# A change to a kernel

A Trainium2 kernel in raw Bass. Each change is traced through the code before it is run; then its result is given, and at the end why.

## The inputs

The reference program's inputs, by name, type and shape:

~~~text
x: float32 [64, 128, 384]
adj: float32 [64, 128, 128]
L0_gnn_Wq: float32 [384, 384]
L0_gnn_Wk: float32 [384, 384]
L0_gnn_Wv: float32 [384, 384]
L0_gnn_bv: float32 [384]
L0_gnn_Wo: float32 [384, 384]
L0_gnn_bo: float32 [384]
L1_gnn_Wl: float32 [2, 384, 384]
L1_gnn_bl: float32 [2, 384]
L1_gnn_Ws: float32 [2, 384, 384]
L1_gnn_bs: float32 [2, 384]
L1_gnn_Wr: float32 [2, 384, 384]
L1_gnn_br: float32 [2, 384]
L1_gnn_ln_w: float32 [2, 384]
L1_gnn_ln_b: float32 [2, 384]
L2_gnn_W_left: float32 [2, 384, 384]
L2_gnn_W_right: float32 [2, 384, 384]
L2_gnn_W_lin: float32 [2, 384, 384]
L2_gnn_b_lin: float32 [2, 384]
L2_gnn_ln_a: float32 [2, 384]
L2_gnn_ln_b: float32 [2, 384]
L3_gnn_Wq: float32 [384, 384]
L3_gnn_bq: float32 [384]
L3_gnn_Wk: float32 [384, 384]
L3_gnn_bk: float32 [384]
L3_gnn_Wv: float32 [384, 384]
L3_gnn_bv: float32 [384]
L3_gnn_beta: float32 []
~~~

## The kernel

This version passes the check below. Parts that the changes do not touch are left out, as marked.

~~~python
from contextlib import ExitStack
import concourse.bass as bass
from concourse import mybir
F32 = mybir.dt.float32
F32R = mybir.dt.float32r
ALU = mybir.AluOpType
ACT = mybir.ActivationFunctionType
AX = mybir.AxisListType
P = 128
D = 384
C = D // P
G = 2
T = G * P
# ... lines 14 to 18 left out
class Signal:
    def __init__(self, sem, per, base):
        self.sem, self.per, self.base = sem, per, base
class Signals:
    START = 32
    def __init__(self, nc, ctx, pairs):
        self.nc, self.ctx, self.pairs = nc, ctx, pairs
        self.count, self.sems, self.open, self.fresh = {}, {}, [], []
    def sem(self, name, start):
        if name not in self.sems:
            self.sems[name] = self.ctx.enter_context(self.nc.semaphore(name))
            self.count[name] = start
            if start:
                self.fresh.append(self.sems[name])
        return self.sems[name]
    def __call__(self, name, per):
        sem = self.sem(name, self.START)
        self.open.append((name, per))
        return Signal(sem, per, self.count[name])
    def once(self, name, n):
# ... lines 39 to 51 stand in the diff
        self.open = []
def at(signal, k, j):
    return signal.base + signal.per * k + j
def dma_at(signal, k, parity):
    return signal.base + signal.per * (k - parity) + 2 * signal.per
class Split:
    def __init__(self, hi, lo):
        self.hi, self.lo = hi, lo
def product(nc, out, left, right, first=True, last=True):
    n = len(left)
    for c in range(n):
        (lh, ll), (rh, rl) = left[c], right[c]
        nc.tensor.matmul(out, lh, rh, start=first and c == 0, stop=False)
        nc.tensor.matmul(out, lh, rl, start=False, stop=False)
        ins = nc.tensor.matmul(out, ll, rh, start=False, stop=last and c == n - 1)
    return ins
def steps(engine, pairs):
    with engine.Fori(0, (pairs - 2) // 2) as i:
        for parity in range(2):
            yield 2 * i + parity, parity, True
    yield pairs - 2, 0, False
def late_steps(engine, pairs):
    with engine.Fori(0, (pairs - 4) // 2) as i:
        yield 2 * i + 1, 1
        yield 2 * i + 2, 0
# ... lines 77 to 122 stand in the diff
        return self.buffer[:, bass.ds(G * (k & (self.SLOTS - 1)), G), :]
    def graph(self, k, g):
        return self.buffer[:, bass.ds(G * (k & (self.SLOTS - 1)) + g, 1), :][:, 0, :]
    def wait_loaded(self, engine, k, parity):
        engine.wait_ge(self.loaded[parity].sem, dma_at(self.loaded[parity], k, parity))
    def load(self, sp, norm, k, parity):
        sp.wait_ge(self.stored[parity].sem, dma_at(self.stored[parity], k - self.SLOTS, parity))
        sp.sem_inc(self.core.unwatched.sem, 1)
        sp.wait_ge(norm.ready.sem, at(norm.ready, k - 1, 0))
# ... lines 132 to 143 stand in the diff
        self.xhat = ctx.enter_context(nc.sbuf_tensor(f"{tag}_xhat", [P, G, D], F32))
        self.stats = ctx.enter_context(nc.sbuf_tensor(f"{tag}_in_stats", [P, G, 6], F32))
        self.moments = ctx.enter_context(nc.sbuf_tensor(f"{tag}_in_moments", [P, G, 2], F32))
        self.log = ctx.enter_context(nc.sbuf_tensor(f"{tag}_in_log", [P, G], F32))
        self.rstd = ctx.enter_context(nc.sbuf_tensor(f"{tag}_in_rstd", [P, G], F32))
        self.stats_done = core.signals("in_stats_done", G)
        self.var_ready = core.signals("in_var_ready", G)
        self.log_done = core.signals("in_log_done", 1)
        self.rstd_ready = core.signals("in_rstd_ready", 1)
        self.ready = core.signals("xhat_ready", G)
    def dve_moments(self, dve, k, parity):
# ... lines 155 to 158 left out
        for g in range(G):
            dve.wait_ge(self.stats_done.sem, at(self.stats_done, k, g + 1))
            dve.sem_inc(self.core.unwatched.sem, 1)
# ... lines 162 to 169 left out
    def dve_xhat(self, dve, k):
        nc = self.nc
        dve.wait_ge(self.rstd_ready.sem, at(self.rstd_ready, k, 1))
# ... lines 173 to 179 stand in the diff
    tag = "l0" if is_first else "l3"
    with ExitStack() as ctx:
        def sb(name, shape, dt=F32):
            return ctx.enter_context(nc.sbuf_tensor(f"{tag}_{name}", shape, dt))
        bv = sb("bv", [P, D])
        consts = [(bv[:, :], core.dram[biases[0]].partition_broadcast(P))]
        if is_first:
            bo = sb("bo", [P, D])
            consts.append((bo[:, :], core.dram[biases[1]].partition_broadcast(P)))
        else:
            bqk_raw = sb("bqk_raw", [P, 2, C])
            bqk = sb("bqk", [P, 2, C])
            beta = sb("beta", [P, 1])
# ... lines 193 to 201 stand in the diff
        kT = sb("kT", [P, 2, C, T])
        v = sb("v", [P, 2, G, HEADS, HP])
# ... lines 204 to 214 left out
        if is_first:
            oT = Split(sb("oT_hi", [P, G, C, P], F32R), sb("oT_lo", [P, G, C, P], F32R))
            xb = sb("xb", [P, G, D])
        SO = ctx.enter_context(nc.psum_tensor(f"{tag}_SO", [P, R, BANK], F32))
        S = SO[:, :, 0:C * P].rearrange("p r (c k) -> p r c k", c=C)
        O = SO[:, :, C * P:C * P + C * HP].rearrange("p r (c e) -> p r c e", c=C)
        back = [ctx.enter_context(nc.psum_tensor(f"{tag}_back{j}", [P, BANK], F32)) for j in range(2)]
        front = [ctx.enter_context(nc.psum_tensor(f"{tag}_front{j}", [P, BANK], F32)) for j in range(2)]
        sig = core.signals
        FI = 4
        BI = 5 if is_first else 3
# ... lines 226 to 243 left out
        ones_set = core.signals.once("ones_set", 1)
        if is_first:
# ... lines 246 to 249 left out
        else:
            x_done = sig("x_done", G)
            bias_step = sig("bias_step", 2)
# ... lines 253 to 259 stand in the diff
            def load_adj(k, parity):
                sp.wait_ge(bias_ready.sem, at(bias_ready, k - 1, 0))
                sp.sem_inc(core.unwatched.sem, 1)
                sp.dma_start(adj[:, parity, :, :],
                             core.dram["adj"][bass.ds(G * k, G), :, :].rearrange("g p d -> p g d")
                             ).then_inc(adj_in[parity].sem, 16)
            def store(k, parity):
                if is_first:
                    for n in OUT:
                        sp.wait_ge(back_free[n % 2].sem, at(back_free[n % 2], k, n // 2 + 1))
                        sp.sem_inc(core.unwatched.sem, 1)
                else:
# ... lines 272 to 280 stand in the diff
                x.load(sp, norm, k + 2, parity)
                load_adj(k + 2, parity)
# ... lines 283 to 289 stand in the diff
                pe.wait_ge(front_free[n % 2].sem, at(front_free[n % 2], k, n // 2))
                return front[n % 2]
# ... lines 292 to 294 left out
            def transpose_h(k):
                pe.wait_ge(norm.ready.sem, at(norm.ready, k, G))
                for n, chunks in enumerate(((0, 1), (2,))):
                    slot = take_front(k, n)
                    for i, c in enumerate(chunks):
                        for g in range(G):
                            ins = nc.tensor.transpose(slot[:, i * T + g * P:i * T + (g + 1) * P],
                                                      norm.xhat[:, g, c * P:(c + 1) * P], core.ident[:, :])
                    ins.then_inc(front_full[n % 2].sem, 1)
            def project(k, which, o_c):
                w, n = weights[which], 2 + 2 * which + o_c // 2
                if o_c == 1:
                    slot = front[n % 2][:, T:2 * T]
                else:
                    if which == 0 and o_c == 0:
# ... lines 310 to 312 left out
                ins = product(nc, slot, [(w.hi[:, c, f], w.lo[:, c, f]) for c in range(C)],
                              [(hT.hi[:, c, :], hT.lo[:, c, :]) for c in range(C)])
                if o_c > 0:
                    ins.then_inc(front_full[n % 2].sem, 1)
            def values(k, g):
# ... lines 318 to 320 left out
                product(nc, slot[:, 0:D], [(hT.hi[:, c, t], hT.lo[:, c, t]) for c in range(C)],
                        [(wv.hi[:, c, :], wv.lo[:, c, :]) for c in range(C)]).then_inc(front_full[n % 2].sem, 1)
# ... lines 323 to 363 left out
            def project_out(k, g):
                wo = weights[3]
                pe.wait_ge(back_free[O_T[g] % 2].sem, at(back_free[O_T[g] % 2], k, O_T[g] // 2 + 1))
                n = OUT[g]
                slot = take_back(k, n)
                product(nc, slot[:, 0:D], [(oT.hi[:, g, c, :], oT.lo[:, g, c, :]) for c in range(C)],
# ... lines 370 to 377 stand in the diff
            scores(0, 0, 0, 0)
            for k, parity, more in steps(pe, NP):
# ... lines 380 to 387 left out
                if is_first:
# ... lines 389 to 440 left out
        def _(act):
            def high_h(k):
                for n, chunks in enumerate(((0, 1), (2,))):
                    act.wait_ge(front_full[n].sem, at(front_full[n], k, 1))
                    src = front[n][:, 0:len(chunks) * T].rearrange("p (c t) -> p c t", t=T)
                    nc.scalar.activation(hT.hi[:, chunks[0]:chunks[-1] + 1, :], src, ACT.Relu).then_inc(hi_ready.sem, 1)
            def copy_qk(k, parity, which, half):
                n = 2 + 2 * which + half
                dst = (qT, kT)[which]
                chunks = ((0, 1), (2,))[half]
                act.wait_ge(front_full[n % 2].sem, at(front_full[n % 2], k, n // 2 + 1))
                if is_first:
                    src = front[n % 2][:, 0:len(chunks) * T].rearrange("p (c t) -> p c t", t=T)
                    ins = nc.scalar.activation(dst[:, parity, chunks[0]:chunks[-1] + 1, :], src, ACT.Copy,
                                               scale=scale if which == 0 else 1.0)
                else:
                    for i, c in enumerate(chunks):
                        ins = nc.scalar.activation(dst[:, parity, c, :], front[n % 2][:, i * T:(i + 1) * T],
                                                   ACT.Identity, bias=bqk[:, which, c:c + 1],
                                                   scale=scale if which == 0 else 1.0)
# ... lines 461 to 467 left out
            def copy_probsT(k, g, c):
                n = PROBS_T[g][c]
                act.wait_ge(back_full[n % 2].sem, at(back_full[n % 2], k, n // 2 + 1))
                nc.scalar.activation(probsT[:, g, c].rearrange("p r k -> p (r k)"), back[n % 2][:, :],
                                     ACT.Copy).then_inc(back_free[n % 2].sem, 1)
            def high_o(k, g):
                n = O_T[g]
# ... lines 475 to 486 stand in the diff
                for half in range(2):
                    copy_qk(0, 0, which, half)
            high_h(1)
            for k, parity, more in steps(act, NP):
# ... lines 491 to 504 left out
                if more:
                    norm.act_rstd(act, k + 2)
                copy_probsT(k, 1, 2)
                if is_first:
                    high_o(k, 0)
                    high_o(k, 1)
                if more:
                    high_h(k + 2)
            k = NP - 1
# ... lines 514 to 522 left out
        def _(dve):
            def low_h(k):
                for n, chunks in enumerate(((0, 1), (2,))):
                    dve.wait_ge(hi_ready.sem, at(hi_ready, k, n + 1))
                    cs = slice(chunks[0], chunks[-1] + 1)
                    src = front[n][:, 0:len(chunks) * T].rearrange("p (c t) -> p c t", t=T)
                    nc.vector.scalar_tensor_tensor(out=hT.lo[:, cs, :], in0=src, scalar=0.0,
                                                   in1=hT.hi[:, cs, :].bitcast(F32), op0=ALU.max,
                                                   op1=ALU.subtract).then_inc(front_free[n].sem, 1)
# ... lines 532 to 555 left out
            def normalise(k, g):
# ... lines 557 to 561 left out
                if is_first:
# ... lines 563 to 571 left out
            def low_o(k, g):
                n = O_T[g]
                dve.wait_ge(oT_hi_ready.sem, at(oT_hi_ready, k, g + 1))
                nc.vector.tensor_tensor(oT.lo[:, g].rearrange("p c t -> p (c t)"), back[n % 2][:, 0:D],
                                        oT.hi[:, g].rearrange("p c t -> p (c t)").bitcast(F32), ALU.subtract
                                        ).then_inc(back_free[n % 2].sem, 1)
            def update_x(k, g):
                xg = x.graph(k, g)
                if is_first:
# ... lines 581 to 585 left out
                else:
                    dve.wait_ge(o_ready.sem, at(o_ready, k, g + 1))
                    nc.vector.tensor_tensor(xg, xg, o[:, g].rearrange("p c r e -> p (c r e)"), ALU.add
# ... lines 589 to 597 stand in the diff
            low_h(1)
            for k, parity, more in steps(dve, NP):
# ... lines 600 to 604 left out
                if is_first:
                    if more:
                        norm.dve_moments(dve, k + 2, parity)
# ... lines 608 to 611 left out
                    if more:
                        norm.dve_xhat(dve, k + 2)
# ... lines 614 to 617 left out
                    if more:
                        low_h(k + 2)
                else:
                    if more:
                        norm.dve_moments(dve, k + 2, parity)
# ... lines 623 to 642 left out
            if is_first:
                low_o(k, 1)
            update_x(k, 1)
        @block.gpsimd
        def _(pool):
            def add_bo(k, parity):
                x.wait_loaded(pool, k, parity)
                for g in range(G):
                    n = OUT[g]
                    pool.wait_ge(back_free[n % 2].sem, at(back_free[n % 2], k - 1, n // 2 + 1))
                    nc.gpsimd.tensor_tensor(xb[:, g, :], x.graph(k, g), bo[:, :],
                                            ALU.add).then_inc(xb_ready.sem, 1)
            def make_bias(k, parity):
                wait_in(pool, adj_in, k, parity)
                pool.wait_ge(s_taken.sem, at(s_taken, k - 1, 0))
                pool.sem_inc(core.unwatched.sem, 1)
                if is_first:
                    nc.gpsimd.tensor_scalar(bias[:, parity], adj[:, parity], 2.0, 0.0, ALU.mult, ALU.add
                                            ).then_inc(bias_ready.sem, 1)
                    return
                nc.gpsimd.tensor_scalar(bias[:, parity], adj[:, parity], 0.0, -9e15, ALU.is_le, ALU.mult
                                        ).then_inc(bias_step.sem, 1)
                nc.gpsimd.tensor_scalar(adj[:, parity], adj[:, parity], beta[:, 0:1], 0.0, ALU.mult, ALU.add
                                        ).then_inc(bias_step.sem, 1)
                pool.wait_ge(bias_step.sem, at(bias_step, k, 2))
# ... lines 668 to 673 stand in the diff
                if is_first:
                    add_bo(k, parity)
            if is_first:
                add_bo(NP - 1, 1)
    sig.end_phase()
class Stage:
    def __init__(self, nc, core, ctx, kind, index, weights, biases, norm):
        self.nc, self.core, self.kind, self.index, self.norm = nc, core, kind, index, norm
        self.weights, self.biases = weights, biases
        tag = f"{'first' if index == 0 else 'second'}"
        self.name = f"l{kind}_{tag}"
        sig = lambda n, per: core.signals(f"{tag}_{n}", per)
        def sb(name, shape, dt=F32):
            return ctx.enter_context(nc.sbuf_tensor(f"{self.name}_{name}", shape, dt))
        self.hT_f = sb("hT", [P, C, T])
        self.hT = Split(sb("hT_hi", [P, C, T], F32R), sb("hT_lo", [P, C, T], F32R))
# ... lines 690 to 726 left out
        self.ctx = ps("ctx")
# ... lines 728 to 766 left out
    def h_copied(self, engine, k):
        for slot in range(2):
            engine.wait_ge(self.free[slot].sem, at(self.free[slot], k, 1))
    def adj_loaded(self, engine, k, parity):
        engine.wait_ge(self.adj_in[parity].sem, dma_at(self.adj_in[parity], k, parity))
    def load_adj(self, sp, k, parity):
        sp.wait_ge(self.E_ready.sem, at(self.E_ready, k - 1, 0))
        sp.sem_inc(self.core.unwatched.sem, 1)
        sp.dma_start(self.adj[:, parity, :, :],
                     self.core.dram["adj"][bass.ds(G * k, G), :, :].rearrange("g p d -> p g d")
                     ).then_inc(self.adj_in[parity].sem, 16)
        if self.kind == 2:
            sp.dma_start(self.adjT[:, parity, :, :],
                         self.core.dram["adjT"][bass.ds(G * k, G), :, :].rearrange("g p d -> p g d")
                         ).then_inc(self.adj_in[parity].sem, 16)
    def pe_transpose_h(self, pe, k):
        nc = self.nc
        src, ready = self.source
# ... lines 785 to 792 left out
    def pe_linear(self, pe, k, w, g, n):
        slot = self.take(pe, k, n)
        t = slice(g * P, (g + 1) * P)
        product(self.nc, slot[:, 0:D], [(self.hT.hi[:, c, t], self.hT.lo[:, c, t]) for c in range(C)],
                [(w.hi[:, c, :], w.lo[:, c, :]) for c in range(C)]).then_inc(self.full[n % 2].sem, 1)
# ... lines 798 to 863 left out
    def act_h(self, act, k):
        nc = self.nc
        for n, chunks in enumerate(((0, 1), (2,))):
            act.wait_ge(self.full[n].sem, at(self.full[n], k, 1))
            for i, c in enumerate(chunks):
                src = self.ring[n][:, i * T:(i + 1) * T]
# ... lines 870 to 876 left out
        nc.scalar.activation(self.hT.hi[:, :, :], self.hT_f[:, :, :], ACT.Copy).then_inc(self.hi_ready.sem, 1)
# ... lines 878 to 892 left out
    def act_messages(self, act, k, side, half):
# ... lines 894 to 896 left out
        nc.scalar.activation(self.mT[:, side, chunks[0]:chunks[-1] + 1, :],
                             self.ring[n % 2][:, 0:len(chunks) * T].rearrange("p (c t) -> p c t", t=T),
                             ACT.Copy).then_inc(self.free[n % 2].sem, 1)
# ... lines 900 to 916 left out
    def dve_low_h(self, dve, k):
        dve.wait_ge(self.hi_ready.sem, at(self.hi_ready, k, 1))
        self.nc.vector.tensor_tensor(self.hT.lo[:, :, :], self.hT_f[:, :, :], self.hT.hi[:, :, :].bitcast(F32),
                                     ALU.subtract).then_inc(self.lo_ready.sem, 1)
# ... lines 921 to 949 left out
    def dve_side(self, dve, k, g, i):
        n = 2 + 3 * g + i
        dve.wait_ge(self.full[n % 2].sem, at(self.full[n % 2], k, n // 2 + 1))
        self.nc.vector.tensor_tensor((self.left, self.right)[i][:, g, :], self.ring[n % 2][:, 0:D],
                                     self.biases[i][:, :], ALU.add).then_inc(self.free[n % 2].sem, 1)
    def dve_triangles(self, dve, k):
        nc = self.nc
        dve.wait_ge(self.ET_full.sem, at(self.ET_full, k, 1))
        src = self.U[:, T:2 * T].rearrange("p (g i) -> p g i", g=G)[:, :, None, :].to_broadcast([P, G, 2, P])
        mask = self.core.triangles[:, None, :, :].to_broadcast([P, G, 2, P])
        nc.vector.tensor_tensor(self.ET[:, :, :, :], src, mask, ALU.mult).then_inc(self.ET_ready.sem, 1)
# ... lines 961 to 981 left out
    def dve_context(self, dve, k, g):
# ... lines 983 to 999 left out
        dve.sem_inc(self.core.unwatched.sem, 1)
        nc.vector.bn_aggr(self.moments[:, g, :], self.stats[:, g, :]).then_inc(self.var_ready.sem, 1)
    def dve_normalise(self, dve, k):
# ... lines 1003 to 1011 left out
        for g in range(G):
            nc.vector.tensor_scalar(self.t[:, g, :], self.c[:, g, :], self.moments[:, g, 0:1], self.rstd[:, g:g + 1],
                                    ALU.subtract, ALU.mult).then_inc(self.t_ready.sem, 1)
    def pool_self(self, pool, k):
        nc = self.nc
        pool.wait_ge(self.diag_ready.sem, at(self.diag_ready, k, 1))
        pool.sem_inc(self.core.unwatched.sem, 1)
# ... lines 1019 to 1027 left out
    def pool_w(self, pool, k, parity):
# ... lines 1029 to 1031 left out
        pool.sem_inc(self.core.unwatched.sem, 1)
        nc.gpsimd.affine_select(out=self.w[:, parity, :, 0, :], in_=self.adjT[:, parity], compare_op=ALU.is_ge, fill=0.0,
                                base=0, pattern=[[0, G], [-1, P]], channel_multiplier=1
                                ).then_inc(self.w_ready.sem, 1)
        nc.gpsimd.affine_select(out=self.w[:, parity, :, 1, :], in_=self.adj[:, parity], compare_op=ALU.is_gt, fill=0.0,
                                base=0, pattern=[[0, G], [1, P]], channel_multiplier=-1
                                ).then_inc(self.w_ready.sem, 1)
    def pool_final(self, pool, k):
# ... lines 1040 to 1042 left out
        x = self.x.pair(k)
# ... lines 1044 to 1049 left out
        pool.sem_inc(self.core.unwatched.sem, 1)
        nc.gpsimd.tensor_scalar(self.t[:, :, :], self.t[:, :, :], 0.0, 0.0, ALU.max, ALU.add
                                ).then_inc(self.final_link.sem, 1)
        pool.wait_ge(self.final_link.sem, at(self.final_link, k, 3))
# ... lines 1054 to 1060 stand in the diff
            return ctx.enter_context(nc.sbuf_tensor(f"g{kind}_{name}", shape, dt))
        biases = [[sb(b.format(j), [P, D]) for b in bias_names] for j in range(2)]
        gammaT, betaT = sb("gammaT", [P, C]), sb("betaT", [P, C])
        gamma, beta = sb("gamma", [P, D]), sb("beta", [P, D])
        dram = core.dram
        consts = [(biases[j][i][:, :], dram[b.format(j)].partition_broadcast(P))
                  for j in range(2) for i, b in enumerate(bias_names)]
# ... lines 1068 to 1075 stand in the diff
        A.source = (norm.xhat, norm.ready)
# ... lines 1077 to 1092 stand in the diff
                x.store(sp, k, parity)
            def load(k, parity):
                A.load_adj(sp, k, parity)
                x.load(sp, norm, k, parity)
                B.load_adj(sp, k, parity)
            load(2, 0)
            for k, parity in late_steps(sp, NP):
                load(k + 2, parity)
# ... lines 1101 to 1107 stand in the diff
                if kind == 1:
                    S.pe_linears(pe, k, 0, (0, 1, 2))
# ... lines 1110 to 1112 left out
                else:
# ... lines 1114 to 1116 left out
                    S.pe_linear(pe, k, S.weights[2], 0, 6)
                    S.pe_scores(pe, k)
                    S.pe_linear(pe, k, S.weights[2], 1, 7)
            def start(S, k):
                S.pe_transpose_h(pe, k)
# ... lines 1122 to 1133 stand in the diff
                    A.pe_linears(pe, k + 1, 0, (0, 1, 2))
                    B.pe_gram(pe, k)
                    A.pe_linears(pe, k + 1, 1, (0,))
# ... lines 1137 to 1152 left out
                else:
# ... lines 1154 to 1157 left out
                    A.pe_linear(pe, k + 1, A.weights[2], 0, 6)
# ... lines 1159 to 1163 left out
                    A.pe_linear(pe, k + 1, A.weights[2], 1, 7)
# ... lines 1165 to 1169 left out
                    B.pe_linear(pe, k, B.weights[2], 0, 6)
                    B.pe_linear(pe, k, B.weights[2], 1, 7)
# ... lines 1172 to 1175 left out
            start(B, NP - 1)
            solo(B, NP - 1)
            B.pe_context(pe, NP - 1, 0)
            B.pe_context(pe, NP - 1, 1)
        @block.scalar
        def _(act):
# ... lines 1182 to 1189 left out
                    S.act_exp_u(act, k)
            def start(S, k):
# ... lines 1192 to 1201 stand in the diff
                A.act_exps(act, k + 1)
                B.act_h(act, k)
# ... lines 1204 to 1206 left out
                if more:
                    norm.act_rstd(act, k + 2)
# ... lines 1209 to 1214 left out
            def body_2(k, more, late):
# ... lines 1216 to 1223 left out
                if more:
                    norm.act_rstd(act, k + 2)
# ... lines 1226 to 1237 left out
            else:
# ... lines 1239 to 1241 left out
                body_2(NP - 2, False, True)
                B.act_rstd(act, NP - 2)
            start(B, NP - 1)
            solo(B, NP - 1)
            B.act_rstd(act, NP - 1)
        @block.vector
        def _(dve):
# ... lines 1249 to 1260 left out
            def start(S, k):
                S.dve_low_h(dve, k)
                if kind == 1:
                    S.dve_shift(dve, k)
                    S.dve_side(dve, k, 0, 0)
            if kind == 2:
                for S in (A, B):
# ... lines 1268 to 1278 stand in the diff
            A.dve_context(dve, 0, 1)
            A.dve_normalise(dve, 0)
            if kind == 1:
                A.dve_side(dve, 1, 0, 0)
            def body_1(k, parity, more):
# ... lines 1284 to 1287 left out
                if more:
                    norm.dve_moments(dve, k + 2, parity)
# ... lines 1290 to 1293 left out
                if more:
                    norm.dve_xhat(dve, k + 2)
# ... lines 1296 to 1311 left out
            def body_2(k, parity, more, late):
# ... lines 1313 to 1320 left out
                if more:
                    norm.dve_xhat(dve, k + 2)
# ... lines 1323 to 1334 left out
            if kind == 1:
                for k, parity, more in steps(dve, NP):
                    body_1(k, parity, more)
            else:
                body_2(0, 0, True, False)
                for k, parity in late_steps(dve, NP):
                    body_2(k, parity, True, True)
                body_2(NP - 2, 0, False, True)
                B.dve_normalise(dve, NP - 2)
            start(B, NP - 1)
            solo(B, NP - 1, 1)
            B.dve_context(dve, NP - 1, 0)
            B.dve_context(dve, NP - 1, 1)
# ... lines 1348 to 1353 stand in the diff
                A.pool_w(pool, 0, 0)
                A.pool_w(pool, 1, 1)
                B.pool_w(pool, 0, 0)
            for k, parity, more in steps(pool, NP):
                if kind == 1:
                    A.pool_self(pool, k + 1)
                    B.pool_self(pool, k)
                else:
                    if more:
                        A.pool_w(pool, k + 2, parity)
                    B.pool_w(pool, k + 1, 1 - parity)
                B.pool_final(pool, k)
            if kind == 1:
                B.pool_self(pool, NP - 1)
            B.pool_final(pool, NP - 1)
    core.signals.end_phase()
def graph_layers_kernel(nc, dram, graphs, phases=(0, 1, 2, 3)):
    core = Core()
    core.dram, core.pairs = dram, graphs // G
    with ExitStack() as ctx:
        def sb(name, shape, dt=F32):
            return ctx.enter_context(nc.sbuf_tensor(name, shape, dt))
        core.signals = Signals(nc, ctx, core.pairs)
        core.unwatched = core.signals.once("unwatched", 0)
        dram["x_mid"] = nc.dram_tensor("x_mid", [graphs, P, D], F32, kind="Internal").ap()
        core.ident = sb("ident", [P, P])
        core.triangles = sb("triangles", [P, 2, P])
# ... lines 1381 to 1388 stand in the diff
                nc.gpsimd.memset(core.triangles[:, :, :], 1.0).then_inc(filled.sem, 1)
                nc.gpsimd.memset(core.ln_eps[:, :], LN_EPS)
                nc.gpsimd.memset(core.eps_l1[:, :], 1e-12)
                nc.gpsimd.memset(core.eps_l2[:, :], 1e-18)
                pool.wait_ge(filled.sem, filled.base + 2)
                nc.gpsimd.affine_select(out=core.ident[:, :], in_=core.ident[:, :], compare_op=ALU.not_equal, fill=1.0,
                                        base=0, pattern=[[-1, P]], channel_multiplier=1).then_inc(filled.sem, 1)
                nc.gpsimd.affine_select(out=core.triangles[:, 0, :], in_=core.triangles[:, 0, :],
                                        compare_op=ALU.is_gt, fill=0.0, base=0, pattern=[[-1, P]],
                                        channel_multiplier=1).then_inc(filled.sem, 1)
                nc.gpsimd.affine_select(out=core.triangles[:, 1, :], in_=core.triangles[:, 1, :],
                                        compare_op=ALU.is_gt, fill=0.0, base=0, pattern=[[1, P]],
                                        channel_multiplier=-1).then_inc(filled.sem, 1)
            @block.scalar
# ... lines 1403 to 1415 stand in the diff
        return np.ascontiguousarray(w.reshape(C, P, D).transpose(1, 0, 2))
    def column(b):
# ... lines 1418 to 1422 left out
    out["l0_bv"], out["l0_bo"] = a["L0_gnn_bv"], a["L0_gnn_bo"]
# ... lines 1424 to 1435 left out
    out["l3_bq"], out["l3_bk"] = column(a["L3_gnn_bq"]), column(a["L3_gnn_bk"])
    out["l3_bv"], out["l3_beta"] = a["L3_gnn_bv"], a["L3_gnn_beta"].reshape(1)
    return {n: np.ascontiguousarray(v) for n, v in out.items()}
def kernel(**inputs):
# ... lines 1440 to 1443 left out
    dram = {n: nc.dram_tensor(f"in_{n}", a.shape, F32, kind="ExternalInput").ap() for n, a in arrays.items()}
    dram["out"] = nc.dram_tensor("out", arrays["x"].shape, F32, kind="ExternalOutput").ap()
# ... lines 1446 to 1448 left out
~~~

## The check

Each version is built for the chip and then run in the instruction-level simulator with its race detector on. The run must end, and the outputs must be finite and agree with the reference within bounds. A version can fail by a data race, a semaphore race, a deadlock, NaN or inf, wrong values, a read of memory that it has not written, or a refusal by the build. The simulator fills memory that was never written with NaN and refuses most reads of bytes that still belong to an earlier tile.

## Change 1, to the kernel above

~~~diff
--- before.py
+++ after.py
@@ -39,13 +39,10 @@
         sem = self.sem(name, 0)
         self.count[name] += n
         return Signal(sem, 0, self.count[name] - n)
-    def raise_fresh(self):
-        nc, fresh, self.fresh = self.nc, self.fresh, []
-        with nc.Block() as block:
-            @block.sync
-            def _(sp):
-                for sem in fresh:
-                    sp.sem_inc(sem, self.START)
+    def raise_fresh(self, sp):
+        for sem in self.fresh:
+            sp.sem_inc(sem, self.START)
+        self.fresh = []
     def end_phase(self):
         for name, per in self.open:
             self.count[name] += per * self.pairs
@@ -77,46 +74,61 @@
     yield pairs - 3, 1
 class Core:
     pass
-def load_weights(nc, core, ctx, names, consts):
-    splits = []
-    for name in names:
-        hi = ctx.enter_context(nc.sbuf_tensor(f"{name}_hi", [P, C, D], F32R))
-        lo = ctx.enter_context(nc.sbuf_tensor(f"{name}_lo", [P, C, D], F32R))
-        splits.append(Split(hi, lo))
-    sig = core.signals
-    with ExitStack() as staging:
-        raw = [staging.enter_context(nc.sbuf_tensor(f"{n}_raw", [P, C, D], F32)) for n in names]
-        consts_in = core.signals.once("consts_in", 16 * len(consts))
-        weight_in = [core.signals.once(f"weight{j}_in", 16) for j in range(len(names))]
-        hi_done = core.signals.once("weight_hi_done", len(names))
-        lo_done = core.signals.once("weight_lo_done", len(names))
-        block = staging.enter_context(nc.Block())
-        @block.sync
-        def _(sp):
-            for j, name in enumerate(names):
-                sp.dma_start(raw[j][:, :, :], core.dram[name]).then_inc(weight_in[j].sem, 16)
-            for dst, src in consts:
-                sp.dma_start(dst, src).then_inc(consts_in.sem, 16)
-            sp.wait_ge(consts_in.sem, consts_in.base + 16 * len(consts))
-        @block.scalar
-        def _(act):
-            for j in range(len(names)):
-                act.wait_ge(weight_in[j].sem, weight_in[j].base + 16)
-                nc.scalar.activation(splits[j].hi[:, :, :], raw[j][:, :, :], ACT.Copy).then_inc(hi_done.sem, 1)
-        @block.vector
-        def _(dve):
-            for j in range(len(names)):
-                dve.wait_ge(hi_done.sem, hi_done.base + j + 1)
-                nc.vector.tensor_tensor(splits[j].lo[:, :, :], raw[j][:, :, :],
-                                        splits[j].hi[:, :, :].bitcast(F32), ALU.subtract).then_inc(lo_done.sem, 1)
-    return splits
-def chunk(ap, c):
-    return ap[:, c, :]
+class Weights:
+    MOST = 6
+    NAMES = [["l0_wq", "l0_wk", "l0_wv", "l0_wo"],
+             ["l1_wl0", "l1_wr0", "l1_ws0", "l1_wl1", "l1_wr1", "l1_ws1"],
+             ["l2_left0", "l2_right0", "l2_lin0", "l2_left1", "l2_right1", "l2_lin1"],
+             ["l3_wq", "l3_wk", "l3_wv"]]
+    def __init__(self, nc, core, ctx, phases):
+        self.nc, self.core, self.phases = nc, core, phases
+        self.raw = [ctx.enter_context(nc.sbuf_tensor(f"weight{j}_raw", [P, C, D], F32)) for j in range(self.MOST)]
+        self.all_arrived = [core.signals.once(f"weight{j}_in", 0) for j in range(self.MOST)]
+        self.hi_done = core.signals.once("weight_hi_done", 0)
+        self.lo_done = core.signals.once("weight_lo_done", 0)
+    def begin_phase(self, ctx, phase):
+        self.names = self.NAMES[phase]
+        self.arrived = [self.core.signals.once(f"weight{j}_in", 16) for j in range(len(self.names))]
+        self.hi_done = self.core.signals.once("weight_hi_done", len(self.names))
+        self.lo_done = self.core.signals.once("weight_lo_done", len(self.names))
+        part = lambda name: ctx.enter_context(self.nc.sbuf_tensor(name, [P, C, D], F32R))
+        self.parts = [Split(part(f"{n}_hi"), part(f"{n}_lo")) for n in self.names]
+        later = [p for p in self.phases if p > phase]
+        self.next = self.NAMES[later[0]] if later else []
+        return self.parts
+    def load(self, sp, names):
+        for j, name in enumerate(names):
+            sp.dma_start(self.raw[j][:, :, :], self.core.dram[name]).then_inc(self.all_arrived[j].sem, 16)
+    def load_next(self, sp):
+        if self.next:
+            sp.wait_ge(self.lo_done.sem, self.lo_done.base + len(self.names))
+            self.load(sp, self.next)
+    def act_high(self, act, first, last):
+        for j in range(first, last):
+            act.wait_ge(self.arrived[j].sem, self.arrived[j].base + 16)
+            self.nc.scalar.activation(self.parts[j].hi[:, :, :], self.raw[j][:, :, :], ACT.Copy
+                                      ).then_inc(self.hi_done.sem, 1)
+    def dve_low(self, dve, first, last):
+        for j in range(first, last):
+            dve.wait_ge(self.hi_done.sem, self.hi_done.base + j + 1)
+            self.nc.vector.tensor_tensor(self.parts[j].lo[:, :, :], self.raw[j][:, :, :],
+                                         self.parts[j].hi[:, :, :].bitcast(F32), ALU.subtract
+                                         ).then_inc(self.lo_done.sem, 1)
+    def wait_split(self, pe, n):
+        pe.wait_ge(self.lo_done.sem, self.lo_done.base + n)
+class Constants:
+    def __init__(self, core, copies):
+        self.copies = copies
+        self.arrived = core.signals.once("constants_in", 16 * len(copies))
+    def load(self, sp):
+        for dst, src in self.copies:
+            sp.dma_start(dst, src).then_inc(self.arrived.sem, 16)
+    def wait(self, engine):
+        engine.wait_ge(self.arrived.sem, self.arrived.base + 16 * len(self.copies))
 class Residual:
     SLOTS = 4
-    def __init__(self, nc, core, ctx, tag, src, dst):
-        self.nc, self.core, self.src, self.dst = nc, core, src, dst
-        self.buffer = ctx.enter_context(nc.sbuf_tensor(f"{tag}_x", [P, self.SLOTS * G, D], F32))
+    def __init__(self, nc, core, src, dst):
+        self.nc, self.core, self.src, self.dst, self.buffer = nc, core, src, dst, core.x_places
         self.loaded = [core.signals(f"x_loaded{j}", 8) for j in range(2)]
         self.stored = [core.signals(f"x_stored{j}", 8) for j in range(2)]
     def pair(self, k):
@@ -132,12 +144,24 @@
         sp.sem_inc(self.core.unwatched.sem, 1)
         sp.dma_start(self.pair(k), self.src[bass.ds(G * k, G), :, :].rearrange("g p d -> p g d")
                      ).then_inc(self.loaded[parity].sem, 16)
+    def start(self, sp, norm):
+        if not self.core.x_ahead:
+            for k in range(2):
+                self.load(sp, norm, k, k)
     def store(self, sp, k, parity):
         sp.dma_start(self.dst[bass.ds(G * k, G), :, :].rearrange("g p d -> p g d"), self.pair(k)
                      ).then_inc(self.stored[parity].sem, 16)
-    def wait_stored(self, sp):
-        for s in self.stored:
-            sp.wait_ge(s.sem, s.base + s.per * self.core.pairs)
+    def finish(self, sp):
+        pairs = self.core.pairs
+        self.core.x_ahead = bool(self.core.weights.next)
+        for j in range(2):
+            s = self.stored[j]
+            if self.core.x_ahead:
+                sp.wait_ge(s.sem, s.base + s.per * (pairs - 2))
+                sp.dma_start(self.pair(j), self.core.dram["x_mid"][G * j:G * j + G].rearrange("g p d -> p g d")
+                             ).then_inc(self.loaded[j].sem, 16)
+            else:
+                sp.wait_ge(s.sem, s.base + s.per * pairs)
 class InputNorm:
     def __init__(self, nc, core, ctx, tag, x):
         self.nc, self.core, self.x = nc, core, x
@@ -173,7 +197,7 @@
         for g in range(G):
             nc.vector.tensor_scalar(self.xhat[:, g, :], self.x.graph(k, g), self.moments[:, g, 0:1],
                                     self.rstd[:, g:g + 1], ALU.subtract, ALU.mult).then_inc(self.ready.sem, 1)
-def attention_phase(nc, core, names, biases, is_first):
+def attention_phase(nc, core, biases, is_first):
     NP = core.pairs
     HP = HD + 1
     scale = D ** -0.5 if is_first else HD ** -0.5
@@ -193,9 +217,10 @@
             consts.append((bqk_raw[:, 0, :], core.dram[biases[1]]))
             consts.append((bqk_raw[:, 1, :], core.dram[biases[2]]))
             consts.append((beta[:, :], core.dram[biases[3]].partition_broadcast(P)))
-        weights = load_weights(nc, core, ctx, names, consts)
+        constants = Constants(core, consts)
+        weights = core.weights.begin_phase(ctx, 0 if is_first else 3)
         wq, wk, wv = weights[:3]
-        x = Residual(nc, core, ctx, tag, core.dram["x" if is_first else "x_mid"], core.dram["x_mid" if is_first else "out"])
+        x = Residual(nc, core, core.dram["x" if is_first else "x_mid"], core.dram["x_mid" if is_first else "out"])
         norm = InputNorm(nc, core, ctx, tag, x)
         hT = Split(sb("hT_hi", [P, C, T], F32R), sb("hT_lo", [P, C, T], F32R))
         qT = sb("qT", [P, 2, C, T])
@@ -253,7 +278,6 @@
             bqk_set = core.signals.once("bqk_set", 1)
         def wait_in(engine, signals, k, parity):
             engine.wait_ge(signals[parity].sem, dma_at(signals[parity], k, parity))
-        core.signals.raise_fresh()
         block = ctx.enter_context(nc.Block())
         @block.sync
         def _(sp):
@@ -272,9 +296,12 @@
                     sp.wait_ge(x_done.sem, at(x_done, k, G))
                     sp.sem_inc(core.unwatched.sem, 1)
                 x.store(sp, k, parity)
+            core.signals.raise_fresh(sp)
+            x.start(sp, norm)
             for k in range(2):
-                x.load(sp, norm, k, k)
                 load_adj(k, k)
+            constants.load(sp)
+            core.weights.load_next(sp)
             x.load(sp, norm, 2, 0)
             load_adj(2, 0)
             for k, parity in late_steps(sp, NP):
@@ -283,7 +310,7 @@
                 store(k - 1, 1 - parity)
             for k in range(NP - 3, NP):
                 store(k, k % 2)
-            x.wait_stored(sp)
+            x.finish(sp)
         @block.tensor
         def _(pe):
             def take_front(k, n):
@@ -370,8 +397,10 @@
                         [(wo.hi[:, c, :], wo.lo[:, c, :]) for c in range(C)]).then_inc(back_full[n % 2].sem, 1)
             transpose_h(0)
             for which in range(2):
+                core.weights.wait_split(pe, which + 1)
                 for c in range(C):
                     project(0, which, c)
+            core.weights.wait_split(pe, len(weights))
             values(0, 0)
             values(0, 1)
             transpose_h(1)
@@ -475,12 +504,15 @@
                 act.wait_ge(back_full[n % 2].sem, at(back_full[n % 2], k, n // 2 + 1))
                 nc.scalar.activation(oT.hi[:, g].rearrange("p c t -> p (c t)"), back[n % 2][:, 0:D],
                                      ACT.Copy).then_inc(oT_hi_ready.sem, 1)
+            core.weights.act_high(act, 0, 1)
             norm.act_rstd(act, 0)
+            core.weights.act_high(act, 1, 2)
+            high_h(0)
+            core.weights.act_high(act, 2, len(weights))
             if not is_first:
+                constants.wait(act)
                 nc.scalar.activation(bqk[:, 0, :], bqk_raw[:, 0, :], ACT.Copy, scale=scale)
                 nc.scalar.activation(bqk[:, 1, :], bqk_raw[:, 1, :], ACT.Copy).then_inc(bqk_set.sem, 1)
-            high_h(0)
-            if not is_first:
                 act.wait_ge(bqk_set.sem, bqk_set.base + 1)
             norm.act_rstd(act, 1)
             for which in range(2):
@@ -589,9 +621,12 @@
                                             ).then_inc(x_done.sem, 1)
             norm.dve_moments(dve, 0, 0)
             norm.dve_xhat(dve, 0)
+            core.weights.dve_low(dve, 0, 1)
+            low_h(0)
+            core.weights.dve_low(dve, 1, len(weights))
             norm.dve_moments(dve, 1, 1)
-            low_h(0)
             norm.dve_xhat(dve, 1)
+            constants.wait(dve)
             dve.wait_ge(ones_set.sem, ones_set.base + 1)
             take_values(0, 0, 0)
             take_values(0, 0, 1)
@@ -668,6 +703,7 @@
                 nc.gpsimd.tensor_tensor(bias[:, parity], bias[:, parity], adj[:, parity], ALU.add
                                         ).then_inc(bias_ready.sem, 1)
             nc.gpsimd.memset(v[:, :, :, :, HD:HP], 1.0).then_inc(ones_set.sem, 1)
+            constants.wait(pool)
             make_bias(0, 0)
             for k, parity, more in steps(pool, NP):
                 make_bias(k + 1, 1 - parity)
@@ -1054,7 +1090,6 @@
         nc.gpsimd.tensor_tensor(x, x, self.t[:, :, :], ALU.add).then_inc(self.final_done.sem, 1)
 def graph_phase(nc, core, kind):
     NP = core.pairs
-    names = {1: ["l1_wl{}", "l1_wr{}", "l1_ws{}"], 2: ["l2_left{}", "l2_right{}", "l2_lin{}"]}[kind]
     bias_names = {1: ["l1_bl{}", "l1_br{}", "l1_bs{}"], 2: ["l2_b{}"]}[kind]
     with ExitStack() as ctx:
         def sb(name, shape, dt=F32):
@@ -1068,8 +1103,9 @@
         consts += [(gammaT[:, :], dram[f"l{kind}_gammaT"]), (betaT[:, :], dram[f"l{kind}_betaT"]),
                    (gamma[:, :], dram[f"l{kind}_gamma"].partition_broadcast(P)),
                    (beta[:, :], dram[f"l{kind}_beta"].partition_broadcast(P))]
-        weights = load_weights(nc, core, ctx, [n.format(j) for j in range(2) for n in names], consts)
-        x = Residual(nc, core, ctx, f"l{kind}", dram["x_mid"], dram["x_mid"])
+        constants = Constants(core, consts)
+        weights = core.weights.begin_phase(ctx, kind)
+        x = Residual(nc, core, dram["x_mid"], dram["x_mid"])
         norm = InputNorm(nc, core, ctx, f"l{kind}", x)
         A = Stage(nc, core, ctx, kind, 0, weights[:3], biases[0], norm)
         B = Stage(nc, core, ctx, kind, 1, weights[3:], biases[1], norm)
@@ -1077,16 +1113,17 @@
         B.source = (A.t, A.t_ready)
         B.x = x
         B.gammaT, B.betaT, B.gamma, B.beta = gammaT, betaT, gamma, beta
-        core.signals.raise_fresh()
         block = ctx.enter_context(nc.Block())
         @block.sync
         def _(sp):
-            for k in range(2):
-                x.load(sp, norm, k, k)
-            for k in range(2):
-                A.load_adj(sp, k, k)
+            core.signals.raise_fresh(sp)
+            x.start(sp, norm)
+            A.load_adj(sp, 0, 0)
+            constants.load(sp)
+            A.load_adj(sp, 1, 1)
             for k in range(2):
                 B.load_adj(sp, k, k)
+            core.weights.load_next(sp)
             def store(k, parity):
                 sp.wait_ge(B.final_done.sem, at(B.final_done, k, 1))
                 sp.sem_inc(core.unwatched.sem, 1)
@@ -1101,7 +1138,7 @@
                 store(k - 1, 1 - parity)
             for k in range(NP - 3, NP):
                 store(k, k % 2)
-            x.wait_stored(sp)
+            x.finish(sp)
         @block.tensor
         def _(pe):
             def solo(S, k):
@@ -1122,12 +1159,15 @@
                 if kind == 1:
                     S.pe_gram(pe, k)
                 else:
+                    core.weights.wait_split(pe, 1 if S is A else 6)
                     S.pe_messages(pe, k, 0, 0)
             start(A, 0)
+            core.weights.wait_split(pe, 3)
             solo(A, 0)
             A.pe_context(pe, 0, 0)
             start(A, 1)
             A.pe_context(pe, 0, 1)
+            core.weights.wait_split(pe, 6)
             for k, parity, more in steps(pe, NP):
                 if kind == 1:
                     B.pe_transpose_h(pe, k)
@@ -1192,10 +1232,14 @@
                 S.act_h(act, k)
                 if kind == 2:
                     S.act_messages(act, k, 0, 0)
+            core.weights.act_high(act, 0, 1)
             norm.act_rstd(act, 0)
+            core.weights.act_high(act, 1, 3)
             start(A, 0)
             norm.act_rstd(act, 1)
             solo(A, 0)
+            core.weights.act_high(act, 3, 6)
+            constants.wait(act)
             start(A, 1)
             A.act_rstd(act, 0)
             def body_1(k, more):
@@ -1268,11 +1312,14 @@
                     nc.vector.memset(S.lin[:, :, D:D + 1], 1.0)
             norm.dve_moments(dve, 0, 0)
             norm.dve_xhat(dve, 0)
+            core.weights.dve_low(dve, 0, 3)
             norm.dve_moments(dve, 1, 1)
+            constants.wait(dve)
             start(A, 0)
             norm.dve_xhat(dve, 1)
             solo(A, 0, 0)
             A.dve_context(dve, 0, 0)
+            core.weights.dve_low(dve, 3, 6)
             A.dve_low_h(dve, 1)
             if kind == 1:
                 A.dve_shift(dve, 1)
@@ -1348,6 +1395,7 @@
             B.dve_normalise(dve, NP - 1)
         @block.gpsimd
         def _(pool):
+            constants.wait(pool)
             if kind == 1:
                 A.pool_self(pool, 0)
             else:
@@ -1381,8 +1429,14 @@
         core.ln_eps = sb("ln_eps", [P, 1])
         core.eps_l1 = sb("eps_l1", [P, 1])
         core.eps_l2 = sb("eps_l2", [P, 1])
+        core.x_places = sb("x", [P, Residual.SLOTS * G, D])
+        core.x_ahead = False
+        core.weights = Weights(nc, core, ctx, phases)
         filled = core.signals.once("constants_filled", 5)
         with nc.Block() as block:
+            @block.sync
+            def _(sp):
+                core.weights.load(sp, Weights.NAMES[phases[0]])
             @block.gpsimd
             def _(pool):
                 nc.gpsimd.memset(core.ident[:, :], 0.0).then_inc(filled.sem, 1)
@@ -1403,13 +1457,13 @@
             def _(act):
                 nc.scalar.preload_act_table_set("natural_log_exp_and_others")
         if 0 in phases:
-            attention_phase(nc, core, ["l0_wq", "l0_wk", "l0_wv", "l0_wo"], ["l0_bv", "l0_bo"], True)
+            attention_phase(nc, core, ["l0_bv", "l0_bo"], True)
         if 1 in phases:
             graph_phase(nc, core, 1)
         if 2 in phases:
             graph_phase(nc, core, 2)
         if 3 in phases:
-            attention_phase(nc, core, ["l3_wq", "l3_wk", "l3_wv"], ["l3_bv", "l3_bq", "l3_bk", "l3_beta"], False)
+            attention_phase(nc, core, ["l3_bv", "l3_bq", "l3_bk", "l3_beta"], False)
 def layout(inputs):
     import numpy as np
     def chunks(w):
~~~

### Trace

1. Hunks in order.
- `raise_fresh` loses its own Block and becomes sp increments of 32.
- `load_weights` becomes `Weights`: six raw buffers, `weight{j}_in`, `weight_hi_done`, `weight_lo_done`. `Constants` gets `constants_in`.
- `Residual` uses the persistent `core.x_places`. `start` is conditional; `finish` waits for fewer stores and loads pairs 0 and 1 for the next phase.
- The attention phase gets new sp order, PE `wait_split` calls, and ACT/DVE splits among the norm work.
- The graph phase gets the same, with weights 3 to 5 split late.
- The top level allocates `x` and the raw buffers, and issues the first weight load in the setup block.

2. Can the moved raise upset a wait? A fresh semaphore starts at 0 with base 32. A producer may add its 1 before sp adds 32; a wait for 33 still needs both. Waits such as `at(norm.ready, -1, 0)` = 30 or a free-slot wait at 32 need the 32 in every case, because the slot counts add only a few before their consumers move. sp raises before its own waits and before its DMAs on `x_loaded`. In later phases only newly created names are in `fresh`. The missing barrier therefore costs delay only.

3. Weight counts. Setup calls `self.load` for four names in phase 0, so `weight0_in` to `weight3_in` reach 16; `begin_phase` gives base 0, and `act_high` waits 16. `load_next` then adds 16 to six semaphores: 0 to 3 reach 32 with phase 1 base 16, while 4 and 5 reach 16 with base 0. The counts fit. Is raw overwritten too early? `load_next` waits `lo_done.base + len(self.names)`. Each low subtraction waits on its high copy, so both readers of each raw buffer are finished.

4. Does PE read halves before they are split? Attention: `wait_split(pe, 1)` precedes q, 2 precedes k, 4 (or 3) precedes values. Graph: kind 2 `start(A)` waits 1 before the left message, 3 precedes `solo(A, 0)`, 6 precedes B. The low count also covers the high copy through `hi_done`. Closed.

5. Is there a cycle at the start? Attention ACT: high 0, rstd 0, high 1, `high_h(0)`, high of the rest, rstd 1. DVE: moments 0, xhat 0, low 0, `low_h(0)`, low of the rest, moments 1, xhat 1. `low_h(0)` needs `high_h(0)`, which needs PE's transpose, which needs xhat 0 only. rstd 1 needs moments 1, which needs the high copies already issued ahead of rstd 1. No cycle there.

6. The graph phase: sp blocks in `load_next` until all six lows are done, after x 0 and 1, both `adj` pairs and constants have been issued. DVE `dve_low(3, 6)` follows `A.dve_context(dve, 0, 0)`, which needs `A.pe_context(pe, 0, 0)`; PE issues that ahead of `start(A, 1)` and of the wait for 6. ACT's high 3 to 5 follow `solo(A, 0)`. None of the printed lines needs pair 2 yet. Left-out stage bodies could matter, but nothing printed forms a cycle.

7. Constants. In attention ACT waits before `bqk_raw`, DVE before its value work, and pool before `make_bias`. In the graph phase DVE waits before `start(A, 0)`, where `dve_side` reads `self.biases`, and pool waits first. ACT waits after `solo(A, 0)`; whether the A stage on ACT reads a constant before that stands in lines left out. The wait is for the full sum of all copies, so no partial count is relied on.

8. Space. Raw takes 6 × 4608 = 27,648 bytes per partition, kept throughout instead of released after staging. `x` is 12,288 bytes, as each phase had already. The phase total cannot be formed from the printed lines.

9. Now `finish`. It waits `s.base + s.per * (pairs - 2)` on `stored[j]`, with per 8. For NP = 8 and parity 0 the stores are pairs 0, 2, 4, 6, 16 each, total 64; the wait is for 48. The intent is that store 4 (slot 4 & 3 = 0) has landed before the DMA into `self.pair(0)`. Which stores are issued when sp reaches this wait? The final loop of stores, `for k in range(NP - 3, NP): store(k, k % 2)`, has already issued 5, 6 and 7. Store 6 also increments `stored[0]`.

10. Is store 4 known complete before store 6 is issued? By hand: `late_steps` gives k = 1 to 5. At k = 3, sp's load(5) waits store 1, then store(2) goes out. At k = 4, load(6) waits `dma_at(stored[0], 2)` = base + 32, with stores 0 and 2 the only ones out: exact. Store(3) follows. At k = 5, load(7) waits store 3, then store(4) goes out. There is no load(8), so nothing waits on store 4. Store(5), store(6), store(7) wait on compute signals (`B.final_done`, or `back_free` in phase 0), which say nothing about store 4's completion.

11. So 4 and 6 are both in flight on one semaphore, and base + 48 can be made of some of store 4's sixteen increments and some of store 6's. The Trainium skill's DMA page states this hazard: two in-flight DMAs sharing a semaphore can pass the earlier one's threshold before it has landed, and completion is not FIFO per issuing engine. Parity 1 has it too, with stores 5 and 7 and the same wait of 48. Earlier code waited for the full `s.per * pairs`, which only all stores together reach; inside the loop the parity split kept one store per semaphore outstanding at each wait.

12. Consequence: the DMA into `self.pair(0)` may be issued while store 4 is still in flight. Is another slot affected? If NP were 2 mod 4, slot 0's last store would be NP − 2, which this wait does not cover at all; the pair count is in lines left out.

13. Remaining places. The ahead loads add 16 to `loaded[j]`; the next phase waits base + 16 with base advanced by 8 × NP, which agrees. In the next phase load(2) waits stored at base, the full previous total, so x_mid and slot 2 are covered there. x_mid pairs 0 and 1 were stored long before: load(4) and load(5) waited on them.

14. Weighing: the split, constants and raise check out on the printed lines. The one defect found is the `finish` wait, which is ambiguous at the end of every phase that has a successor. The ambiguous wait is met before the load behind it, so a semaphore race is expected. The remaining doubt is whether the detector treats stores on one queue as completing in order; the unformed space total is a smaller doubt.

Verdict before the run: it fails with a semaphore race (chance of passing: 23 in 100).

### Result

The version failed with a semaphore race.

~~~text
SemaphoreRace: SP (I-331) waits for semaphore $113 x_stored0 >= 272, which can be met by SP (I-314) (incremented it to 272) and also by SP (I-324) (incremented it to 288): on hardware the wait may pass after either.
~~~

## Trying a fix

Steps 9 to 11 found it: `finish` waits for `x_stored0` >= 272 = 32 + 8 × (32 − 2), base 32 and 32 pairs likely. Store 28 raises it to 272, store 30 to 288. Waiting for the full 288, and likewise on `x_stored1`, leaves no uncounted store.

~~~diff
--- before.py
+++ after.py
@@ -158,5 +158,5 @@
             s = self.stored[j]
             if self.core.x_ahead:
-                sp.wait_ge(s.sem, s.base + s.per * (pairs - 2))
+                sp.wait_ge(s.sem, s.base + s.per * pairs)
                 sp.dma_start(self.pair(j), self.core.dram["x_mid"][G * j:G * j + G].rearrange("g p d -> p g d")
                              ).then_inc(self.loaded[j].sem, 16)
~~~

All stores of a parity are now counted before its ahead load, so the ambiguous wait goes, for either parity. The load still precedes the next phase, whose `load(2)` wait is already met. No count or space changes. The remaining risk is a hidden fault in a later phase, where ahead loads no longer tie DVE's start to `raise_fresh` on SP. Chance of passing: 72 in 100.

The patched version passed the check.

The run confirms that waiting for every store removes the race; the patched version was not run on a chip. The patch cures the fault, with more order than slots 0 and 1 need at 32 pairs: each ahead load now also waits for the last store of its parity, an overlap the change had sought. The loads still go out before the next phase. A wait for the older store, placed before `store(NP - 2, 0)` and `store(NP - 1, 1)`, would be the place to keep it.

## Why change 1 failed

The deciding rule is on the Trainium skill's DMA page: two in-flight DMAs that share a semaphore can fill each other's count. Where a wait counts the increment of a DMA not yet known complete and leaves another DMA's uncounted, the uncounted one is safe only when it is ordered after the wait or after the counted increments. Before the change, `wait_stored` left no store uncounted.

On a chip the early pass lets the ahead load be issued while store NP − 4 still reads `self.pair(0)`. Within one ring the load's later write comes after the store's earlier read; nothing orders the two across engines, so an overwrite would need different engines to carry the read and the write of the same bytes (not run).

The trace in hindsight. The verdict before the run was right. Steps 9 to 11 decided it, and they hold: the trace's example of 8 pairs shows the same pattern as the message. The early issue named in step 12 is removed in the patched version by the same full wait. Step 12's doubt about a pair count of 2 mod 4 closes for the failing version if the message's phase is the first, since 32 pairs is a multiple of 4; in the patched version the full wait covers that case too. Step 14's doubt is settled: for this wait, the detector does not take the increments of the two stores on one queue to land in order. Steps 6 and 7 rested partly on left-out stage lines, and step 8's space total was unformed; the patched version passed with both as they stood.

To carry over. When a wait for all DMAs on a semaphore is lowered to wait for all but the last, check that the increments of the last are ordered after that wait, or after the increments that it counts, as by an earlier wait for the same count; otherwise its increments can meet the threshold while an earlier DMA is still in flight.
